# A change to a kernel

A Trainium2 kernel in raw Bass. Each change is traced through the code before it is run; then its result is given, and at the end why.

## The inputs

From the reference program:

~~~python
kernel_name = 'mk_adj_resnorm_d2_adj_r2_0a8c50'
~~~

The reference program's inputs, by name, type and shape:

~~~text
x: float32 [8, 1024, 512]
adj: float32 [8, 1024, 1024]
L0_gnn_mean_relation: float32 [4]
L0_gnn_precision_relation: float32 [4]
L0_gnn_W: float32 [4, 128, 512]
L1_gnn_router_w: float32 [512, 4]
L1_gnn_router_b: float32 [4]
L1_gnn_expert_w: float32 [4, 512, 512]
L1_gnn_bn_gamma: float32 [4, 512]
L1_gnn_bn_beta: float32 [4, 512]
~~~

## The kernel

This version passes the check below. Parts that the changes do not touch are left out, as marked.

~~~python
from contextlib import ExitStack
import concourse.bass as bass
from concourse import mybir
ALU = mybir.AluOpType
ACT = mybir.ActivationFunctionType
F32 = mybir.dt.float32
F16 = mybir.dt.float16
I32 = mybir.dt.int32
AX_X = mybir.AxisListType.X
P = 128
LN_EPS = 1e-5
BN_EPS = 1e-5
SUM_SCALE = 2.0 ** 60
X_SCALE = 2.0 ** 4
W0_SCALE = 2.0 ** 8
ADJ_SCALE = 2.0 ** 10
X1_SCALE = 2.0 ** 8
Z_SCALE = 2.0
W_SCALE = 2.0 ** 8
SOLO = 2
OTHERS = (0, 1, 3)
COLUMN = {0: 0, 1: 1, 3: 2, 2: 3}
ADJ_RING = 3
X_RING = 10
RING = 6
Z_LAG = 10
O_LAG = 14
def wait(eng, sem, value):
    if value > 0:
        eng.wait_ge(sem, value)
def gnn_program(nc, x, adj, mean_rel, prec_rel, w0, router_w, router_b, expert_w, gamma, beta, x1_spill,
                out_spill, w_planes, out):
    NB, NR, D = x.shape
    NK = mean_rel.shape[0]
    E = expert_w.shape[0]
    T = NR // P
    C = D // P
    G = 4
    HALF = NR // 2
    TILES = NB * T
    KW = D // NK
    LAST = TILES + O_LAG + 2
    KEPT = TILES - O_LAG - 1
    assert T == 8 and C == 4 and NK == 4 and HALF == 512 and KW == P and E == 4
    with ExitStack() as ctx:
        def sb(name, shape, dt=F32):
            return ctx.enter_context(nc.sbuf_tensor(name, shape, dt))
        def sem(name):
            return ctx.enter_context(nc.semaphore(name))
        def sems(name, n):
            return [sem(f"{name}{i}") for i in range(n)]
        adj_in = sb("adj_in", [P, ADJ_RING, NR])
        x_in = sb("x_in", [P, X_RING, D])
        adjT = sb("adjT", [P, 2, 2, T, NR], F16)
        x1p = sb("x1p", [P, 2, 2, T, D], F16)
        w_sel = sb("w_sel", [P, 2, C, D], F16)
# ... lines 57 to 65 left out
        neg_mu = sb("neg_mu", [P, NK])
        two_var = sb("two_var", [P, NK])
# ... lines 68 to 82 left out
        o_mv = sb("o_mv", [P, NB, C, 2])
        rw = sb("rw", [P, C, E])
        rb = sb("rb", [1, E])
        iota_f = sb("iota_f", [1, E])
        iota_i = sb("iota_i", [1, E], I32)
        sumT = sb("sumT", [P, C])
        sc = sb("sc", [1, E])
        sc_max = sb("sc_max", [1, 1])
        sc_idx = sb("sc_idx", [1, 1])
        sc_int = sb("sc_int", [1, 2], I32)
        hot_row = sb("hot_row", [1, NB, E])
        hot = sb("hot", [P, NB, E])
        hot_part = sb("hot_part", [P, NB, E])
# ... lines 96 to 106 left out
        ps_t = ctx.enter_context(nc.psum_tensor("ps_t", [P, 2, 512], F32))
        ps_z = ctx.enter_context(nc.psum_tensor("ps_z", [P, 2, 512], F32))
        ps_h = ctx.enter_context(nc.psum_tensor("ps_h", [P, 2, 512], F32))
        ps_o = ctx.enter_context(nc.psum_tensor("ps_o", [P, 512], F32))
        ps_s = ctx.enter_context(nc.psum_tensor("ps_s", [P, 512], F32))
        tot = ps_t[:].rearrange("p a n -> p (a n)")
        adj_landed, x_landed = sems("adj_landed", ADJ_RING), sems("x_landed", X_RING)
        adj_turned, x_turned = sems("adj_turned", 2), sems("x_turned", 2)
        x1_stored, o_stored = sems("x1_stored", X_RING // 2), sems("o_stored", 2)
        w_landed, w0_landed = sem("w_landed"), sem("w0_landed")
        experts_landed, planes_stored = sems("experts_landed", E), sem("planes_stored")
        gauss_landed, router_landed, bn_landed = sem("gauss_landed"), sem("router_landed"), sem("bn_landed")
        pe_h, pe_z, pe_o = (sem(f"pe_{k}") for k in ("h", "z", "o"))
# ... lines 120 to 122 left out
        act_w0 = sem("act_w0")
        act_bn, act_relu, act_lnv2, act_rstd2, act_out = (sem(f"act_{k}") for k in ("bn", "relu", "lnv2", "rstd2", "out"))
        dve_tot, dve_ws, dve_rest, dve_y, dve_stat, dve_mv = (
            sem(f"dve_{k}") for k in ("tot", "ws", "rest", "y", "stat", "mv"))
        dve_z, dve_ostat, dve_omv, dve_sumT = (sem(f"dve_{k}") for k in ("z", "ostat", "omv", "sumT"))
        dve_routing, dve_route, dve_alpha, dve_const = (sem(f"dve_{k}") for k in ("routing", "route", "alpha", "const"))
        dve_w0, dve_wlo, dve_bn = sem("dve_w0"), sem("dve_wlo"), sem("dve_bn")
        dve_y2, dve_stat2, dve_mv2 = (sem(f"dve_{k}") for k in ("y2", "stat2", "mv2"))
        pool_const, pool_whi, pool_nmr = sem("pool_const"), sem("pool_whi"), sem("pool_nmr")
        pool_half, pool_var, pool_rstd = sem("pool_half"), sem("pool_var"), sem("pool_rstd")
        pool_as, pool_ah, pool_al = (sem(f"pool_{k}") for k in ("as", "ah", "al"))
        pool_xs, pool_xh, pool_xl = (sem(f"pool_{k}") for k in ("xs", "xh", "xl"))
        pool_neg, pool_x1, pool_1h, pool_1l = (sem(f"pool_{k}") for k in ("neg", "x1", "1h", "1l"))
        o_back, x1_back, y_stored = (sems(name, RING) for name in ("o_back", "x1_back", "y_stored"))
        xT, x_cut = x_turn[:, 0], x_turn[:, 1]
        def flat(tensor, names):
            return tensor.rearrange(f"p {names} -> p ({names})")
        PART = T * D // 2
# ... lines 141 to 144 left out
        def part(whole, i, at=0):
            return whole[:, at + i * PART:at + (i + 1) * PART]
        def parts(whole, i):
            return [part(whole, i), part(whole, i + 1)]
        FIRST_KEPT = (TILES - T) % X_RING
# ... lines 150 to 164 left out
            [h.rearrange("p (t n) -> p t n", t=G) for h in y] for y in y_areas[1:]]
        bn_a = o_stage[:, 1, 0:2 * NB * C * E]
        def o_chunk(i, k):
            return o_buf[i][k // 2][:, k % 2, :]
        def y_row(i, t):
            return y_buf[i][t // G][:, t % G, :]
        expert_in = flat(adjT[:, 1], "h t n").bitcast(F32).rearrange("p (e n) -> p e n", e=E)
        plane_buf = [flat(x1p[:, 1], "h t n").rearrange("p (e a n) -> p e a n", e=2, a=2),
                     flat(zT[:], "a h c n").rearrange("p (e a n) -> p e a n", e=2, a=2)]
        def planes(e):
            return plane_buf[e // 2][:, e % 2]
        w0_banks = [ps_z[:, 0, :], ps_z[:, 1, :], ps_o[:], ps_s[:]]
        w0_in = wgt_flat[:, 3 * NR:3 * NR + NK * D].rearrange("p (k d) -> p k d", k=NK)
        ps_y = [ps_t[:, 0, :], ps_t[:, 1, :], ps_h[:, 0, :], ps_h[:, 1, :]]
        def batch_of(n):
            return NB - 1 - n if n < 2 else n - 2
        def landed(sems_, n):
            return sems_[n % RING], n // RING * 32 + (32 if n % RING else 0)
        def second_bank(u):
            return u > KEPT and u % 2 == 1
        def ps_out(u):
            return ps_t[:, 0, :] if second_bank(u) else ps_o[:]
        def out_unit(u):
            half, k = u % T // G, u % G
            if u >= KEPT:
                return o_chunk(0 if u // T == NB - 1 else 1, k)[:, half * HALF:(half + 1) * HALF]
            return o_stage[:, k % 2, :]
        BN_VAR, BN_DONE = 12, 19
        block = ctx.enter_context(nc.Block())
        @block.sync
        def _(sp):
            sp.dma_start(neg_mu[:], mean_rel.rearrange("(o k) -> o k", o=1).broadcast_to([P, NK])).then_inc(gauss_landed, 16)
            sp.dma_start(two_var[:], prec_rel.rearrange("(o k) -> o k", o=1).broadcast_to([P, NK])).then_inc(gauss_landed, 16)
            adj_tiles = adj.rearrange("b (t p) n -> (b t) p n", p=P)
            x_tiles = x.rearrange("b (t p) n -> (b t) p n", p=P)
            x1_pairs = x1_spill.rearrange("b (g t p) n -> (b g) p t n", t=2, p=P)
            def load_adj(m):
                wait(sp, act_solo, m - ADJ_RING + 1)
                sp.dma_start(adj_in[:, m % ADJ_RING, :], adj_tiles[m]).then_inc(adj_landed[m % ADJ_RING], 16)
            def load_x(m):
                if m >= X_RING:
                    pair = (m - X_RING) // 2
                    sp.wait_ge(x1_stored[pair % 5], 16 * (pair // 5 + 1))
                    sp.wait_ge(pool_1l, m - X_RING + 1)
                sp.dma_start(x_in[:, m % X_RING, :], x_tiles[m]).then_inc(x_landed[m % X_RING], 16)
            def turn_adj(m):
                b, t = m // T, m % T
                if m == T:
                    sp.wait_ge(dve_wlo, E)
                if t == 0:
                    wait(sp, pe_z, (b - 2) * T + G)
                if t == G:
                    wait(sp, pe_z, (b - 2) * T + T)
                sp.wait_ge(pool_al, m + 1)
                sp.dma_start_transpose(adjT[:, b % 2, :, :, t * P:(t + 1) * P].rearrange("p h t n -> p (h t) n"),
                                       flat(adj_cut[:, m % 2], "h n")).then_inc(adj_turned[m % 2], 16)
            def turn_x(m):
                wait(sp, pe_h, m - 1)
                sp.wait_ge(pool_xl, m + 1)
                sp.dma_start_transpose(xT[:, m % 2].rearrange("p h c n -> p (h c) n"),
                                       flat(x_cut[:, m % 2], "h c n")).then_inc(x_turned[m % 2], 16)
            load_adj(0)
            load_x(0)
            sp.dma_start(w0_in, w0.rearrange("n o d -> o n d")).then_inc(w0_landed, 16)
            load_adj(1)
            load_x(1)
            load_x(2)
            turn_adj(0)
            turn_x(0)
            sp.dma_start(rw[:], router_w.rearrange("(c p) e -> p c e", p=P)).then_inc(router_landed, 16)
            sp.dma_start(rb[:], router_b.rearrange("(o e) -> o e", o=1)).then_inc(router_landed, 16)
            turn_x(1)
            for n in range(LAST):
                b, u = n // T, n - O_LAG
# ... lines 239 to 247 left out
                if u % T == 0 and 0 <= u < TILES:
# ... lines 249 to 251 left out
                    if u == 0:
                        sp.wait_ge(planes_stored, 16 * E)
                    e = sp.value_load(sc_int[0:1, m % 2:m % 2 + 1], min_val=0, max_val=E - 1)
                    sp.dma_start(w_sel[:], w_planes[e]).then_inc(w_landed, 16)
                if n + 1 < TILES:
                    turn_adj(n + 1)
                if 0 <= u - 1 < KEPT:
                    half, k = (u - 1) % T // G, (u - 1) % G
                    sp.wait_ge(act_o, u)
                    dst = out_spill.rearrange("b (c p) n -> b c p n", p=P)[(u - 1) // T, k, :, half * HALF:(half + 1) * HALF]
                    sp.dma_start(dst, o_stage[:, k % 2, :]).then_inc(o_stored[k % 2], 16)
                if n + 2 < TILES:
                    turn_x(n + 2)
                if n < E:
                    sp.dma_start(expert_in[:, n, :].rearrange("p (c k) -> p c k", c=C),
                                 expert_w.rearrange("e (c p) k -> e p c k", p=P)[n]).then_inc(experts_landed[n], 16)
                if 2 <= n < 2 + E:
                    sp.wait_ge(dve_wlo, n - 1)
                    sp.dma_start(w_planes[n - 2].rearrange("p a c k -> p a (c k)"), planes(n - 2)).then_inc(planes_stored, 16)
                if n == 7:
                    with nc.allow_non_contiguous_dma("two small transposed tables"):
                        for k in range(C):
                            sp.dma_start(gamT[:, :, k], gamma[:, k * P:(k + 1) * P].rearrange("e p -> p e")).then_inc(bn_landed, 16)
                            sp.dma_start(betT[:, :, k], beta[:, k * P:(k + 1) * P].rearrange("e p -> p e")).then_inc(bn_landed, 16)
            def fetch_o(n):
                i, b = n % RING, batch_of(n)
                if n == 1:
                    sp.wait_ge(o_stored[0], KEPT // 2 * 16 + 16)
                    sp.wait_ge(dve_ws, NK * (TILES - 1))
                    for half in (slice(0, HALF // 2), slice(HALF // 2, HALF)):
                        sp.dma_start(o_chunk(i, 0)[:, half], out_spill[b, 0:P, half]).then_inc(o_back[i], 16)
                elif 1 < n < NB:
                    if n < RING:
                        sp.wait_ge(pe_z, TILES - T if n == 2 else TILES)
                        if n == 5:
                            sp.wait_ge(pe_h, TILES)
# ... lines 288 to 296 left out
            def store_y(n):
                for g in range(2):
                    sp.wait_ge(act_out, n * T + (g + 1) * G)
                    dst = out.rearrange("b (g t p) n -> b g p t n", g=2, p=P)[batch_of(n), g]
                    sp.dma_start(dst, y_buf[n % RING][g]).then_inc(y_stored[n % RING], 16)
# ... lines 302 to 327 left out
        def _(pool):
            g = nc.gpsimd
            def cut_adj(m):
                tile, cut = adj_in[:, m % ADJ_RING, :], adj_cut[:, m % 2]
                pool.wait_ge(adj_landed[m % ADJ_RING], 16 * (m // ADJ_RING + 1))
                g.tensor_scalar(tile, tile, ADJ_SCALE, 1.0, ALU.mult, ALU.mult).then_inc(pool_as, 1)
                pool.wait_ge(pool_as, m + 1)
                wait(pool, adj_turned[m % 2], 16 * (m // 2))
                g.tensor_scalar(cut[:, 0, :], tile, 1.0, 1.0, ALU.mult, ALU.mult).then_inc(pool_ah, 1)
                pool.wait_ge(pool_ah, m + 1)
                g.tensor_tensor(cut[:, 1, :], tile, cut[:, 0, :], ALU.subtract).then_inc(pool_al, 1)
            def cut_x(m):
                tile, cut = x_in[:, m % X_RING, :], x_cut[:, m % 2].rearrange("p h c n -> p h (c n)")
                pool.wait_ge(x_landed[m % X_RING], 16 * (m // X_RING + 1))
                g.tensor_scalar(tile, tile, X_SCALE, 1.0, ALU.mult, ALU.mult).then_inc(pool_xs, 1)
                pool.wait_ge(pool_xs, m + 1)
                wait(pool, x_turned[m % 2], 16 * (m // 2))
                g.tensor_scalar(cut[:, 0, :], tile, 1.0, 1.0, ALU.mult, ALU.mult).then_inc(pool_xh, 1)
                pool.wait_ge(pool_xh, m + 1)
                g.tensor_tensor(cut[:, 1, :], tile, cut[:, 0, :], ALU.subtract).then_inc(pool_xl, 1)
            def norm_pair(p):
                pool.wait_ge(pool_half, 1)
                pool.wait_ge(dve_mv, 2 * p + 2)
                g.tensor_scalar(rstd[:, p % 2, :], y_mv[:, p % 2, :, 1], X1_SCALE ** -2, LN_EPS * (X_SCALE / X1_SCALE) ** 2,
                                ALU.mult, ALU.add).then_inc(pool_var, 1)
                pool.wait_ge(pool_var, p + 1)
                g.tensor_tensor(rstd[:, p % 2, :], rstd[:, p % 2, :], minus_half[:], ALU.pow).then_inc(pool_rstd, 1)
                g.tensor_scalar(neg_mean[:, p % 2, :], y_mv[:, p % 2, :, 0], -1.0, 1.0, ALU.mult, ALU.mult).then_inc(pool_neg, 1)
                pool.wait_ge(pool_neg, p + 1)
                pool.wait_ge(pool_rstd, p + 1)
                for m in (2 * p, 2 * p + 1):
                    b, t = m // T, m % T
                    row = x_in[:, m % X_RING, :]
                    g.tensor_scalar(row, row, neg_mean[:, p % 2, m % 2:m % 2 + 1], rstd[:, p % 2, m % 2:m % 2 + 1],
                                    ALU.add, ALU.mult).then_inc(pool_x1, 1)
                    pool.wait_ge(pool_x1, m + 1)
                    if t == 0:
                        wait(pool, pe_z, (b - 1) * T)
                        if b == 1:
                            pool.wait_ge(planes_stored, 16 * E)
                    g.tensor_scalar(x1p[:, b % 2, 0, t, :], row, 1.0, 1.0, ALU.mult, ALU.mult).then_inc(pool_1h, 1)
                    pool.wait_ge(pool_1h, m + 1)
                    g.tensor_tensor(x1p[:, b % 2, 1, t, :], row, x1p[:, b % 2, 0, t, :], ALU.subtract).then_inc(pool_1l, 1)
            g.memset(minus_half[:], -0.5).then_inc(pool_half, 1)
            g.memset(ident[:], 0.0).then_inc(pool_const, 1)
            pool.wait_ge(pool_const, 1)
            g.affine_select(out=ident[:], in_=ident[:], compare_op=ALU.not_equal, fill=1.0, base=0,
                            pattern=[[-1, P]], channel_multiplier=1).then_inc(pool_const, 1)
            g.iota(iota_i[:], pattern=[[1, E]], base=0, channel_multiplier=0).then_inc(pool_const, 1)
            cut_adj(0)
            cut_x(0)
            cut_x(1)
            for n in range(TILES + 4):
                if n + 1 < TILES:
                    cut_adj(n + 1)
                if n + 2 < TILES:
                    cut_x(n + 2)
                if n < E:
                    pool.wait_ge(experts_landed[n], 16)
                    g.tensor_scalar(planes(n)[:, 0, :], expert_in[:, n, :], W_SCALE, 1.0, ALU.mult,
                                    ALU.mult).then_inc(pool_whi, 1)
                if n % 2 == 1 and 0 <= n - 3 < TILES:
                    norm_pair((n - 3) // 2)
            for n in range(NB):
                for h in range(2):
                    r = n % 2 * 2 + h
                    pool.wait_ge(act_rstd2, 2 * n + h + 1)
                    wait(pool, act_out, (n - 2) * T + h * G + G)
                    g.tensor_tensor(r_nmr[:, r, :], r_mv[:, r, :, 0], r_std[:, r, :], ALU.mult).then_inc(pool_nmr, 1)
                    pool.wait_ge(pool_nmr, 4 * n + 2 * h + 1)
                    g.tensor_scalar(r_nmr[:, r, :], r_nmr[:, r, :], -1.0, 1.0, ALU.mult, ALU.mult).then_inc(pool_nmr, 1)
        @block.scalar
        def _(act):
            s = nc.scalar
            s.preload_act_table_set("natural_log_exp_and_others")
            act.wait_ge(dve_alpha, 2)
            s.activation(root_sq[:], two_var[:], ACT.Ln).then_inc(act_root, 1)
            act.wait_ge(act_root, 1)
            s.activation(root[:], root_sq[:], ACT.Exp, scale=-0.5).then_inc(act_root, 1)
            act.wait_ge(dve_const, 3)
            spread = [act.alloc_register(f"spread{k}") for k in range(NK)]
            for k in range(NK):
                act.reg_load(spread[k], root_sq[0:1, k:k + 1].bitcast(I32))
            def square(n, k, to):
                s.activation(to, adj_in[:, n % ADJ_RING, :], ACT.Square, bias=neg_mu[:, k:k + 1],
                             scale=spread[k]).then_inc(act_sq, 1)
            def weigh_others(n):
                act.wait_ge(act_sq, NK * n + NK - 1)
                w = flat(wgt[:, n % 2], "k n")
                s.activation(w, w, ACT.Exp, scale=-1.0).then_inc(act_w, 1)
            def weigh_solo(n):
                act.wait_ge(act_sq, NK * n + NK)
                wait(act, dve_ws, NK * n - 1)
                s.activation(tot, adj_in[:, n % ADJ_RING, :], ACT.Exp, scale=-1.0).then_inc(act_solo, 1)
            def sum_reciprocal(m):
                act.wait_ge(dve_tot, 3 * m + 3)
                s.activation(tot, tot, ACT.Ln, scale=SUM_SCALE).then_inc(act_ln, 1)
                act.wait_ge(act_ln, m + 1)
                s.activation(tot, tot, ACT.Exp, scale=-1.0).then_inc(act_rec, 1)
            for n in range(LAST):
                if n < TILES:
                    act.wait_ge(pool_as, n + 1)
                    wait(act, dve_ws, NK * (n - 1))
                    if n == 1:
                        act.wait_ge(pe_w0, C)
                    for j, k in enumerate(OTHERS):
                        square(n, k, wgt[:, n % 2, j, :])
                u = n - Z_LAG - 1
                if 0 <= u < TILES:
                    half, k = u % T // G, u % G
                    act.wait_ge(pe_z, u + 1)
                    if k == 0:
                        wait(act, pe_o, u - G)
                    if u == 0:
                        act.wait_ge(planes_stored, 16 * E)
                    s.activation(zT[:, 0, half, k, :], ps_z[:, u % 2, :], ACT.Copy,
                                 scale=Z_SCALE / (ADJ_SCALE * X1_SCALE)).then_inc(act_z, 1)
                u = n - O_LAG - 1
                if 0 <= u < TILES:
                    k = u % G
                    act.wait_ge(pe_o, u + 1)
                    if u >= KEPT:
                        act.wait_ge(dve_ws, NK * (TILES if u // T == NB - 1 else TILES - 1))
                        for j in range(2):
                            act.wait_ge(adj_turned[j], 16 * TILES // 2)
                    else:
                        wait(act, o_stored[k % 2], u // 2 * 16)
                        wait(act, dve_ostat, u - 1)
                    s.activation(out_unit(u), ps_out(u), ACT.Copy, scale=1.0 / (Z_SCALE * W_SCALE)).then_inc(act_o, 1)
                if 0 <= n - 1 < TILES:
                    sum_reciprocal(n - 1)
# ... lines 459 to 463 left out
                if n == 0:
                    for c in range(C):
                        act.wait_ge(pe_w0, c + 1)
                        s.activation(w0T[:, 0, c, :], w0_banks[c], ACT.Copy, scale=W0_SCALE).then_inc(act_w0, 1)
            act.wait_ge(dve_bn, BN_VAR)
            s.activation(e_lnv[:], e_sq[:], ACT.Ln, bias=eps_bn).then_inc(act_bn, 1)
            act.wait_ge(act_bn, 1)
            s.activation(e_scale[:], e_lnv[:], ACT.Exp, scale=-0.5).then_inc(act_bn, 1)
            act.wait_ge(dve_bn, BN_DONE)
            def relu(n, chunks):
                i, b = n % RING, batch_of(n)
                if chunks[0] == 0:
                    wait(act, act_o, TILES if n < 2 else 0)
                    wait(act, *landed(o_back, n))
                pieces = [slice(0, NR)]
# ... lines 479 to 481 left out
                for piece in pieces:
                    for k in chunks:
                        s.activation(o_chunk(i, k)[:, piece], o_chunk(i, k)[:, piece], ACT.Relu,
                                     bias=b_bias[:, b, k:k + 1], scale=b_scale[:, b, k:k + 1]).then_inc(act_relu, 1)
            def scales(n, h):
                r = n % 2 * 2 + h
                act.wait_ge(dve_mv2, n * T + (h + 1) * G)
                s.activation(r_var[:, r, :], r_mv[:, r, :, 1], ACT.Ln, bias=eps_out).then_inc(act_lnv2, 1)
                act.wait_ge(act_lnv2, 2 * n + h + 1)
                s.activation(r_std[:, r, :], r_var[:, r, :], ACT.Exp, scale=-0.5).then_inc(act_rstd2, 1)
            def norm(n, h, rows):
                r = n % 2 * 2 + h
                act.wait_ge(pool_nmr, 4 * n + 2 * h + 2)
                for t in rows:
                    row = y_row(n % RING, h * G + t)
                    s.activation(row, row, ACT.Identity, bias=r_nmr[:, r, t:t + 1],
                                 scale=r_std[:, r, t:t + 1]).then_inc(act_out, 1)
            for n in range(NB + 2):
                if n < NB:
# ... lines 501 to 514 left out
        def _(dve):
# ... lines 516 to 519 left out
            v.memset(eps_out, LN_EPS * X1_SCALE ** 2)
            dve.wait_ge(gauss_landed, 32)
            v.tensor_tensor(two_var[:], two_var[:], two_var[:], ALU.mult).then_inc(dve_alpha, 1)
            dve.wait_ge(dve_alpha, 1)
            v.tensor_scalar(two_var[:], two_var[:], 1e-14, 2.0, ALU.add, ALU.mult).then_inc(dve_alpha, 1)
            dve.wait_ge(act_root, 2)
            v.tensor_tensor(root_sq[:], root[:], root[:], ALU.mult).then_inc(dve_alpha, 1)
            dve.wait_ge(dve_alpha, 3)
            v.tensor_tensor(root_sq[:], root_sq[:], two_var[:], ALU.mult).then_inc(dve_alpha, 1)
            dve.wait_ge(dve_alpha, 4)
            v.tensor_scalar(root_sq[:], root_sq[:], -0.5, 1.5, ALU.mult, ALU.add).then_inc(dve_alpha, 1)
            dve.wait_ge(dve_alpha, 5)
            v.tensor_tensor(root[:], root[:], root_sq[:], ALU.mult).then_inc(dve_const, 1)
            dve.wait_ge(dve_const, 1)
            v.scalar_tensor_tensor(out=neg_mu[:], in0=neg_mu[:], scalar=-1.0, in1=root[:],
                                   op0=ALU.mult, op1=ALU.mult).then_inc(dve_const, 1)
            v.tensor_scalar(root_sq[:], root[:], 1.0 / ADJ_SCALE, None, ALU.mult).then_inc(dve_const, 1)
            def split_w0():
                for c in range(C):
                    dve.wait_ge(act_w0, c + 1)
                    v.scalar_tensor_tensor(out=w0T[:, 1, c, :], in0=w0_banks[c], scalar=W0_SCALE, in1=w0T[:, 0, c, :],
                                           op0=ALU.mult, op1=ALU.subtract).then_inc(dve_w0, 1)
                dve.wait_ge(router_landed, 32)
                dve.wait_ge(pool_const, 3)
                v.tensor_copy(iota_f[:], iota_i[:]).then_inc(dve_w0, 1)
            done = [0]
            def then(ins):
                done[0] += 1
                ins.then_inc(dve_bn, 1)
                dve.wait_ge(dve_bn, done[0])
            def expert_shares():
                dve.wait_ge(pe_hot, 1)
                then(v.tensor_copy(hot[:], ps_s[:, 64:64 + NB * E].rearrange("p (b e) -> p b e", b=NB)))
                then(v.tensor_reduce(e_cnt[:], hot[:].rearrange("p b e -> p e b"), AX_X, ALU.add))
                then(v.tensor_scalar(e_cnt[:], e_cnt[:], 1.0 / NR, None, ALU.max))
                then(v.reciprocal(e_cnt[:], e_cnt[:]))
                for b in range(NB):
                    last = v.tensor_tensor(hot_part[:, b, :], hot[:, b, :], e_cnt[:], ALU.mult)
                then(last)
                dve.wait_ge(bn_landed, 16 * 2 * C)
                v.tensor_scalar(betT[:], betT[:], X1_SCALE, None, ALU.mult)
                then(v.tensor_scalar(gamT[:], gamT[:], X1_SCALE, None, ALU.mult))
            def route(n, k):
                if n % T != 4 or not 0 < n // T <= NB:
                    return
                b = n // T - 1
                if k == 0:
                    dve.wait_ge(pe_score, b + 1)
                    step = v.scalar_tensor_tensor(out=sc[:], in0=ps_s[0:1, 8:8 + E], scalar=1.0 / (NR * X1_SCALE),
                                                  in1=rb[:], op0=ALU.mult, op1=ALU.add)
                else:
                    dve.wait_ge(dve_routing, 5 * b + k)
                if k == 1:
                    step = v.reduce_max(sc_max[:], sc[:], AX_X)
                if k == 2:
                    step = v.tensor_scalar(sc[:], sc[:], sc_max[0:1, 0:1], float(E), ALU.is_lt, ALU.mult)
                if k == 3:
                    step = v.tensor_tensor(sc[:], sc[:], iota_f[:], ALU.add)
                if k == 4:
                    step = v.tensor_reduce(sc_idx[:], sc[:], AX_X, ALU.min)
                if k < 5:
                    step.then_inc(dve_routing, 1)
                else:
                    v.tensor_copy(sc_int[0:1, b % 2:b % 2 + 1], sc_idx[:])
                    v.tensor_scalar(hot_row[:, b, :], iota_f[:], sc_idx[0:1, 0:1], None,
                                    ALU.is_equal).then_inc(dve_route, 1)
            def low_z(u):
                dve.wait_ge(act_z, u + 1)
                half, k = u % T // G, u % G
                v.scalar_tensor_tensor(out=zT[:, 1, half, k, :], in0=ps_z[:, u % 2, :],
                                       scalar=Z_SCALE / (ADJ_SCALE * X1_SCALE), in1=zT[:, 0, half, k, :],
                                       op0=ALU.mult, op1=ALU.subtract).then_inc(dve_z, 1)
            def y_stats(m):
                dve.wait_ge(dve_y, m + 1)
                v.bn_stats(y_stat[:, m % 2, :], x_in[:, m % X_RING, :]).then_inc(dve_stat, 1)
            def y_mean_var(m):
                dve.wait_ge(dve_stat, m + 1)
                wait(dve, pool_x1, m // 2 * 2 - 2)
                v.memset(pad, 0.0)
                v.bn_aggr(y_mv[:, m // 2 % 2, m % 2, :], y_stat[:, m % 2, :]).then_inc(dve_mv, 1)
            def o_stats(u):
                b, half, k = u // T, u % T // G, u % G
                dve.wait_ge(act_o, u + 1)
                v.bn_stats(o_stat[:, b % 2, k, half, :], out_unit(u)).then_inc(dve_ostat, 1)
                if half == 1 and k == 3:
                    dve.wait_ge(dve_ostat, u + 1)
                    v.memset(pad, 0.0)
                    for c in range(C):
                        last = v.bn_aggr(o_mv[:, b, c, :], o_stat[:, b % 2, c, :, :].rearrange("p h s -> p (h s)"))
                    last.then_inc(dve_omv, 1)
            def row_sums(m):
                dve.wait_ge(act_rec, m + 1)
                for j in range(NK - 1):
                    v.scalar_tensor_tensor(out=wgt[:, m % 2, j, :], in0=wgt[:, m % 2, j, :],
                                           scalar=SUM_SCALE / W0_SCALE, in1=tot, op0=ALU.mult, op1=ALU.mult,
                                           accum_out=wsum[:, m % 2, j:j + 1]).then_inc(dve_ws, 1)
                    route(m + 1, j)
                dve.wait_ge(dve_ws, NK * m + NK - 1)
                v.tensor_reduce(rest[:], wsum[:, m % 2, 0:NK - 1], AX_X, ALU.add).then_inc(dve_rest, 1)
                dve.wait_ge(dve_rest, m + 1)
                v.tensor_scalar(wsum[:, m % 2, NK - 1:NK], rest[:], -1.0, NR / W0_SCALE,
                                ALU.mult, ALU.add).then_inc(dve_ws, 1)
                route(m + 1, 3)
            def weighted(m):
                dve.wait_ge(pe_h, m + 1)
                dve.wait_ge(pool_xl, m + 1)
                dve.wait_ge(dve_ws, NK * m + NK)
                row = x_in[:, m % X_RING, :]
                for k in range(NK):
                    f = slice(k * KW, (k + 1) * KW)
                    last = v.scalar_tensor_tensor(out=row[:, f], in0=ps_h[:, m % 2, f],
                                                  scalar=wsum[:, m % 2, COLUMN[k]:COLUMN[k] + 1],
                                                  in1=row[:, f], op0=ALU.mult, op1=ALU.add)
                    if k % 2 == 0:
                        route(m + 1, 4 + k // 2)
                last.then_inc(dve_y, 1)
            def sums(n):
                dve.wait_ge(act_w, n + 1)
                dve.wait_ge(act_solo, n + 1)
                for j in range(NK - 1):
                    wait(dve, dve_tot, 3 * n + j if j else 0)
                    v.tensor_tensor(tot, tot, wgt[:, n % 2, j, :], ALU.add).then_inc(dve_tot, 1)
            for n in range(LAST):
                if 0 <= n - 2 < TILES:
                    y_stats(n - 2)
                if 0 <= n - Z_LAG - 1 < TILES:
                    low_z(n - Z_LAG - 1)
                if 0 <= n - 2 < TILES:
                    y_mean_var(n - 2)
                if 0 <= n - O_LAG - 1 < TILES:
                    o_stats(n - O_LAG - 1)
                if 1 <= n <= E:
                    e = n - 1
                    dve.wait_ge(pool_whi, e + 1)
                    v.scalar_tensor_tensor(out=planes(e)[:, 1, :], in0=expert_in[:, e, :], scalar=W_SCALE,
                                           in1=planes(e)[:, 0, :], op0=ALU.mult, op1=ALU.subtract).then_inc(dve_wlo, 1)
                if n % T == 3 and 0 < n // T <= NB:
                    b = n // T - 1
                    dve.wait_ge(pe_mean, b + 1)
                    v.tensor_copy(sumT[:], ps_s[:, 0:C]).then_inc(dve_sumT, 1)
                    dve.wait_ge(dve_sumT, 2 * b + 1)
                    v.tensor_tensor(sumT[:], sumT[:], ps_s[:, C:2 * C], ALU.add).then_inc(dve_sumT, 1)
                if 0 <= n - 1 < TILES:
                    row_sums(n - 1)
                    weighted(n - 1)
                else:
                    for k in range(6):
                        route(n, k)
                if n < TILES:
                    sums(n)
                if n == 0:
                    split_w0()
                if n == TILES + 6:
# ... lines 673 to 706 left out
            def tail_stats(j):
                dve.wait_ge(dve_y2, j + 1)
                wait(dve, dve_mv2, j - 1)
                v.bn_stats(y_stat[:, j % 2, :], y_row(j // T % RING, j % T)).then_inc(dve_stat2, 1)
            def tail_mean_var(j):
                n, t = j // T, j % T
                dve.wait_ge(dve_stat2, j + 1)
                if t % G == 0:
                    wait(dve, act_out, (n - 2) * T + t + G)
                if j == NB * T - 1:
                    dve.wait_ge(dve_mv2, j)
                v.memset(pad, 0.0)
                v.bn_aggr(r_mv[:, n % 2 * 2 + t // G, t % G, :], y_stat[:, j % 2, :]).then_inc(dve_mv2, 1)
            dve.wait_ge(pool_1l, TILES)
            dve.wait_ge(dve_mv, TILES)
            for j in range(NB * T + 2):
                if j < NB * T:
# ... lines 724 to 727 left out
                    dve.wait_ge(pe_back, j + 1)
                    v.tensor_tensor(row, ps_y[t % 4], row, ALU.add).then_inc(dve_y2, 1)
                if 0 <= j - 1 < NB * T:
                    tail_stats(j - 1)
# ... lines 732 to 734 left out
        def _(pe):
            te = nc.tensor
            PRODUCTS = ((0, 0), (0, 1), (1, 0))
            pe.wait_ge(pool_const, 2)
            pe.wait_ge(w0_landed, 16)
            for c in range(C):
                for n in range(NK):
                    last = te.transpose(w0_banks[c][:, n * P:(n + 1) * P], w0_in[:, n, c * P:(c + 1) * P], ident[:])
                last.then_inc(pe_w0, 1)
            pe.wait_ge(dve_w0, C + 1)
            def mean(b, half):
                for c in range(C):
                    for t in range(half * G, (half + 1) * G):
                        for side in range(2):
                            at = half * C + c
                            last = te.matmul(ps_s[:, at:at + 1], x1p[:, b % 2, side, t, c * P:(c + 1) * P], ones_h[:, 0:1],
                                             start=(t % G + side == 0), stop=(t % G == G - 1 and side == 1))
                return last
            def h_product(n):
                pe.wait_ge(x_turned[n % 2], 16 * (n // 2 + 1))
                wait(pe, dve_y, n - 1)
                for c in range(C):
                    for i, (left, right) in enumerate(PRODUCTS):
                        last = te.matmul(ps_h[:, n % 2, :], xT[:, n % 2, left, c, :], w0T[:, right, c, :],
                                         start=(c + i == 0), stop=(c == C - 1 and i == 2))
                last.then_inc(pe_h, 1)
            def z_product(u):
                b, half, k = u // T, u % T // G, u % G
                if u % T == 0:
                    pe.wait_ge(pool_1l, u + T)
                    mean(b, 1).then_inc(pe_mean, 1)
                    for j in range(2):
                        pe.wait_ge(adj_turned[j], 16 * (u + T) // 2)
                wait(pe, dve_z, u - 1)
                for t in range(T):
                    for i, (left, right) in enumerate(PRODUCTS):
# ... lines 771 to 774 left out
            def o_product(u):
                half, k = u % T // G, u % G
                if u % T == 0:
                    pe.wait_ge(w_landed, 16 * (u // T + 1))
                if k == 0:
                    pe.wait_ge(dve_z, u + G)
                if second_bank(u):
                    pe.wait_ge(dve_ws, NK * TILES)
                wait(pe, act_o, u - 1 if u > KEPT + 1 else u)
                for c in range(C):
                    for i, (left, right) in enumerate(PRODUCTS):
# ... lines 786 to 788 left out
            for n in range(LAST):
                if n % T == 4 and 0 < n // T <= NB:
                    b = n // T - 1
                    pe.wait_ge(dve_sumT, 2 * b + 2)
                    for c in range(C):
                        last = te.matmul(ps_s[0:1, 8:8 + E], sumT[:, c:c + 1], rw[:, c, :],
                                         start=(c == 0), stop=(c == C - 1))
                    last.then_inc(pe_score, 1)
                if n == TILES + 5:
                    pe.wait_ge(dve_route, NB)
                    te.matmul(ps_s[:, 64:64 + NB * E], ones[0:1, :], hot_row[:].rearrange("o b e -> o (b e)"),
                              start=True, stop=True).then_inc(pe_hot, 1)
# ... lines 801 to 822 left out
_INS = ['x', 'adj', 'L0_gnn_mean_relation', 'L0_gnn_precision_relation', 'L0_gnn_W', 'L1_gnn_router_w',
        'L1_gnn_router_b', 'L1_gnn_expert_w', 'L1_gnn_bn_gamma', 'L1_gnn_bn_beta']
def kernel(**inputs):
# ... lines 826 to 831 left out
    for name in _INS:
        a = _np.ascontiguousarray(inputs[name])
        arrays[f"in_{name}_dram"] = a
        args.append(nc.dram_tensor(f"in_{name}_dram", a.shape, _mybir.dt.from_np(a.dtype), kind="ExternalInput").ap())
    nb, rows, width = inputs['x'].shape
    x1_spill = nc.dram_tensor("x1_spill", (nb, rows, width), F32, kind="Internal").ap()
    out_spill = nc.dram_tensor("out_spill", (nb, width, rows), F32, kind="Internal").ap()
    out = nc.dram_tensor("out_0_dram", (nb, rows, width), F32, kind="ExternalOutput").ap()
    experts, _, wide = inputs['L1_gnn_expert_w'].shape
    w_planes = nc.dram_tensor("w_planes", (experts, 128, 2, width // 128, wide), _mybir.dt.float16, kind="Internal").ap()
# ... lines 842 to 845 left out
~~~

## The check

Each version is built for the chip and then run in the instruction-level simulator with its race detector on. The run must end, and the outputs must be finite and agree with the reference within bounds. A version can fail by a data race, a semaphore race, a deadlock, NaN or inf, wrong values, a read of memory that it has not written, or a refusal by the build. The simulator fills memory that was never written with NaN and refuses most reads of bytes that still belong to an earlier tile.

## Change 1, to the kernel above

~~~diff
--- before.py
+++ after.py
@@ -86,7 +86,7 @@
         iota_f = sb("iota_f", [1, E])
         iota_i = sb("iota_i", [1, E], I32)
         sumT = sb("sumT", [P, C])
-        sc = sb("sc", [1, E])
+        sc_rank = sb("sc_rank", [1, E])
         sc_max = sb("sc_max", [1, 1])
         sc_idx = sb("sc_idx", [1, 1])
         sc_int = sb("sc_int", [1, 2], I32)
@@ -110,6 +110,7 @@
         ps_o = ctx.enter_context(nc.psum_tensor("ps_o", [P, 512], F32))
         ps_s = ctx.enter_context(nc.psum_tensor("ps_s", [P, 512], F32))
         tot = ps_t[:].rearrange("p a n -> p (a n)")
+        sc, sc_place = ps_s[0:1, 16:16 + E], ps_s[0:1, 24:24 + E]
         adj_landed, x_landed = sems("adj_landed", ADJ_RING), sems("x_landed", X_RING)
         adj_turned, x_turned = sems("adj_turned", 2), sems("x_turned", 2)
         x1_stored, o_stored = sems("x1_stored", X_RING // 2), sems("o_stored", 2)
@@ -128,7 +129,7 @@
         dve_routing, dve_route, dve_alpha, dve_const = (sem(f"dve_{k}") for k in ("routing", "route", "alpha", "const"))
         dve_w0, dve_wlo, dve_bn = sem("dve_w0"), sem("dve_wlo"), sem("dve_bn")
         dve_y2, dve_stat2, dve_mv2 = (sem(f"dve_{k}") for k in ("y2", "stat2", "mv2"))
-        pool_const, pool_whi, pool_nmr = sem("pool_const"), sem("pool_whi"), sem("pool_nmr")
+        act_whi, pool_const, pool_nmr = sem("act_whi"), sem("pool_const"), sem("pool_nmr")
         pool_half, pool_var, pool_rstd = sem("pool_half"), sem("pool_var"), sem("pool_rstd")
         pool_as, pool_ah, pool_al = (sem(f"pool_{k}") for k in ("as", "ah", "al"))
         pool_xs, pool_xh, pool_xl = (sem(f"pool_{k}") for k in ("xs", "xh", "xl"))
@@ -168,11 +169,16 @@
             return o_buf[i][k // 2][:, k % 2, :]
         def y_row(i, t):
             return y_buf[i][t // G][:, t % G, :]
-        expert_in = flat(adjT[:, 1], "h t n").bitcast(F32).rearrange("p (e n) -> p e n", e=E)
+        early_in = flat(adjT[:, 1], "h t n").bitcast(F32).rearrange("p (e n) -> p e n", e=E)
+        late_in = flat(w_sel[:], "a c n").bitcast(F32)
         plane_buf = [flat(x1p[:, 1], "h t n").rearrange("p (e a n) -> p e a n", e=2, a=2),
                      flat(zT[:], "a h c n").rearrange("p (e a n) -> p e a n", e=2, a=2)]
         def planes(e):
             return plane_buf[e // 2][:, e % 2]
+        def expert_in(e):
+            return early_in[:, e, :] if e < E - 1 else late_in
+        def expert_half(i):
+            return i // 2, slice(i % 2 * C * D // 2, (i % 2 + 1) * C * D // 2)
         w0_banks = [ps_z[:, 0, :], ps_z[:, 1, :], ps_o[:], ps_s[:]]
         w0_in = wgt_flat[:, 3 * NR:3 * NR + NK * D].rearrange("p (k d) -> p k d", k=NK)
         ps_y = [ps_t[:, 0, :], ps_t[:, 1, :], ps_h[:, 0, :], ps_h[:, 1, :]]
@@ -193,8 +199,6 @@
         block = ctx.enter_context(nc.Block())
         @block.sync
         def _(sp):
-            sp.dma_start(neg_mu[:], mean_rel.rearrange("(o k) -> o k", o=1).broadcast_to([P, NK])).then_inc(gauss_landed, 16)
-            sp.dma_start(two_var[:], prec_rel.rearrange("(o k) -> o k", o=1).broadcast_to([P, NK])).then_inc(gauss_landed, 16)
             adj_tiles = adj.rearrange("b (t p) n -> (b t) p n", p=P)
             x_tiles = x.rearrange("b (t p) n -> (b t) p n", p=P)
             x1_pairs = x1_spill.rearrange("b (g t p) n -> (b g) p t n", t=2, p=P)
@@ -210,7 +214,7 @@
             def turn_adj(m):
                 b, t = m // T, m % T
                 if m == T:
-                    sp.wait_ge(dve_wlo, E)
+                    sp.wait_ge(dve_wlo, 2 * (E - 1))
                 if t == 0:
                     wait(sp, pe_z, (b - 2) * T + G)
                 if t == G:
@@ -223,12 +227,16 @@
                 sp.wait_ge(pool_xl, m + 1)
                 sp.dma_start_transpose(xT[:, m % 2].rearrange("p h c n -> p (h c) n"),
                                        flat(x_cut[:, m % 2], "h c n")).then_inc(x_turned[m % 2], 16)
+            def load_expert(e):
+                sp.dma_start(expert_in(e).rearrange("p (c k) -> p c k", c=C),
+                             expert_w.rearrange("e (c p) k -> e p c k", p=P)[e]).then_inc(experts_landed[e], 16)
             load_adj(0)
             load_x(0)
             sp.dma_start(w0_in, w0.rearrange("n o d -> o n d")).then_inc(w0_landed, 16)
             load_adj(1)
             load_x(1)
             load_x(2)
+            load_expert(0)
             turn_adj(0)
             turn_x(0)
             sp.dma_start(rw[:], router_w.rearrange("(c p) e -> p c e", p=P)).then_inc(router_landed, 16)
@@ -262,12 +270,12 @@
                     sp.dma_start(dst, o_stage[:, k % 2, :]).then_inc(o_stored[k % 2], 16)
                 if n + 2 < TILES:
                     turn_x(n + 2)
-                if n < E:
-                    sp.dma_start(expert_in[:, n, :].rearrange("p (c k) -> p c k", c=C),
-                                 expert_w.rearrange("e (c p) k -> e p c k", p=P)[n]).then_inc(experts_landed[n], 16)
-                if 2 <= n < 2 + E:
-                    sp.wait_ge(dve_wlo, n - 1)
-                    sp.dma_start(w_planes[n - 2].rearrange("p a c k -> p a (c k)"), planes(n - 2)).then_inc(planes_stored, 16)
+                if n in (0, 2, 4):
+                    load_expert(n // 2 + 1)
+                if n in (3, 5, 7, 9):
+                    e = (n - 3) // 2
+                    sp.wait_ge(dve_wlo, 2 * e + 2)
+                    sp.dma_start(w_planes[e].rearrange("p a c k -> p a (c k)"), planes(e)).then_inc(planes_stored, 16)
                 if n == 7:
                     with nc.allow_non_contiguous_dma("two small transposed tables"):
                         for k in range(C):
@@ -382,10 +390,6 @@
                     cut_adj(n + 1)
                 if n + 2 < TILES:
                     cut_x(n + 2)
-                if n < E:
-                    pool.wait_ge(experts_landed[n], 16)
-                    g.tensor_scalar(planes(n)[:, 0, :], expert_in[:, n, :], W_SCALE, 1.0, ALU.mult,
-                                    ALU.mult).then_inc(pool_whi, 1)
                 if n % 2 == 1 and 0 <= n - 3 < TILES:
                     norm_pair((n - 3) // 2)
             for n in range(NB):
@@ -399,6 +403,8 @@
         @block.scalar
         def _(act):
             s = nc.scalar
+            act.dma_start(two_var[:], prec_rel.rearrange("(o k) -> o k", o=1).broadcast_to([P, NK])).then_inc(gauss_landed, 16)
+            act.dma_start(neg_mu[:], mean_rel.rearrange("(o k) -> o k", o=1).broadcast_to([P, NK])).then_inc(gauss_landed, 16)
             s.preload_act_table_set("natural_log_exp_and_others")
             act.wait_ge(dve_alpha, 2)
             s.activation(root_sq[:], two_var[:], ACT.Ln).then_inc(act_root, 1)
@@ -432,6 +438,10 @@
                         act.wait_ge(pe_w0, C)
                     for j, k in enumerate(OTHERS):
                         square(n, k, wgt[:, n % 2, j, :])
+                if 1 <= n <= 2 * E:
+                    e, part_ = expert_half(n - 1)
+                    act.wait_ge(experts_landed[e], 16)
+                    s.activation(planes(e)[:, 0, part_], expert_in(e)[:, part_], ACT.Copy, scale=W_SCALE).then_inc(act_whi, 1)
                 u = n - Z_LAG - 1
                 if 0 <= u < TILES:
                     half, k = u % T // G, u % G
@@ -541,7 +551,8 @@
                                            op0=ALU.mult, op1=ALU.subtract).then_inc(dve_w0, 1)
                 dve.wait_ge(router_landed, 32)
                 dve.wait_ge(pool_const, 3)
-                v.tensor_copy(iota_f[:], iota_i[:]).then_inc(dve_w0, 1)
+                v.tensor_scalar(iota_f[:], iota_i[:], 1.0 / E, None, ALU.mult).then_inc(dve_w0, 1)
+                v.tensor_scalar(sc_place, iota_i[:], 1.0 / E, None, ALU.mult).then_inc(dve_w0, 1)
             done = [0]
             def then(ins):
                 done[0] += 1
@@ -565,23 +576,22 @@
                 b = n // T - 1
                 if k == 0:
                     dve.wait_ge(pe_score, b + 1)
-                    step = v.scalar_tensor_tensor(out=sc[:], in0=ps_s[0:1, 8:8 + E], scalar=1.0 / (NR * X1_SCALE),
+                    step = v.scalar_tensor_tensor(out=sc, in0=ps_s[0:1, 8:8 + E], scalar=1.0 / (NR * X1_SCALE),
                                                   in1=rb[:], op0=ALU.mult, op1=ALU.add)
                 else:
-                    dve.wait_ge(dve_routing, 5 * b + k)
+                    dve.wait_ge(dve_routing, 4 * b + k)
                 if k == 1:
-                    step = v.reduce_max(sc_max[:], sc[:], AX_X)
+                    step = v.reduce_max(sc_max[:], sc, AX_X)
                 if k == 2:
-                    step = v.tensor_scalar(sc[:], sc[:], sc_max[0:1, 0:1], float(E), ALU.is_lt, ALU.mult)
+                    step = v.scalar_tensor_tensor(out=sc_rank[:], in0=sc, scalar=sc_max[0:1, 0:1], in1=iota_f[:],
+                                                  op0=ALU.is_lt, op1=ALU.add)
                 if k == 3:
-                    step = v.tensor_tensor(sc[:], sc[:], iota_f[:], ALU.add)
-                if k == 4:
-                    step = v.tensor_reduce(sc_idx[:], sc[:], AX_X, ALU.min)
-                if k < 5:
+                    step = v.tensor_reduce(sc_idx[:], sc_rank[:], AX_X, ALU.min)
+                if k < 4:
                     step.then_inc(dve_routing, 1)
                 else:
-                    v.tensor_copy(sc_int[0:1, b % 2:b % 2 + 1], sc_idx[:])
-                    v.tensor_scalar(hot_row[:, b, :], iota_f[:], sc_idx[0:1, 0:1], None,
+                    v.tensor_scalar(sc_int[0:1, b % 2:b % 2 + 1], sc_idx[:], float(E), None, ALU.mult)
+                    v.tensor_scalar(hot_row[:, b, :], sc_place, sc_idx[0:1, 0:1], None,
                                     ALU.is_equal).then_inc(dve_route, 1)
             def low_z(u):
                 dve.wait_ge(act_z, u + 1)
@@ -630,8 +640,8 @@
                     last = v.scalar_tensor_tensor(out=row[:, f], in0=ps_h[:, m % 2, f],
                                                   scalar=wsum[:, m % 2, COLUMN[k]:COLUMN[k] + 1],
                                                   in1=row[:, f], op0=ALU.mult, op1=ALU.add)
-                    if k % 2 == 0:
-                        route(m + 1, 4 + k // 2)
+                    if k == 1:
+                        route(m + 1, 4)
                 last.then_inc(dve_y, 1)
             def sums(n):
                 dve.wait_ge(act_w, n + 1)
@@ -648,11 +658,11 @@
                     y_mean_var(n - 2)
                 if 0 <= n - O_LAG - 1 < TILES:
                     o_stats(n - O_LAG - 1)
-                if 1 <= n <= E:
-                    e = n - 1
-                    dve.wait_ge(pool_whi, e + 1)
-                    v.scalar_tensor_tensor(out=planes(e)[:, 1, :], in0=expert_in[:, e, :], scalar=W_SCALE,
-                                           in1=planes(e)[:, 0, :], op0=ALU.mult, op1=ALU.subtract).then_inc(dve_wlo, 1)
+                if 1 <= n <= 2 * E:
+                    e, part_ = expert_half(n - 1)
+                    dve.wait_ge(act_whi, n)
+                    v.scalar_tensor_tensor(out=planes(e)[:, 1, part_], in0=expert_in(e)[:, part_], scalar=W_SCALE,
+                                           in1=planes(e)[:, 0, part_], op0=ALU.mult, op1=ALU.subtract).then_inc(dve_wlo, 1)
                 if n % T == 3 and 0 < n // T <= NB:
                     b = n // T - 1
                     dve.wait_ge(pe_mean, b + 1)
@@ -663,7 +673,7 @@
                     row_sums(n - 1)
                     weighted(n - 1)
                 else:
-                    for k in range(6):
+                    for k in range(5):
                         route(n, k)
                 if n < TILES:
                     sums(n)
@@ -741,7 +751,7 @@
                 for n in range(NK):
                     last = te.transpose(w0_banks[c][:, n * P:(n + 1) * P], w0_in[:, n, c * P:(c + 1) * P], ident[:])
                 last.then_inc(pe_w0, 1)
-            pe.wait_ge(dve_w0, C + 1)
+            pe.wait_ge(dve_w0, C + 2)
             def mean(b, half):
                 for c in range(C):
                     for t in range(half * G, (half + 1) * G):
~~~

### Trace

1. Hunks in order.
- `sc` leaves SBUF and becomes `ps_s[0:1, 16:20]`. `sc_place` is `ps_s[0:1, 24:28]`. `sc_rank` takes the old 16-byte SBUF slot.
- `pool_whi` is replaced by `act_whi`.
- `expert_in` becomes a function: experts 0–2 in `adjT[:, 1]`, expert 3 in `w_sel`. `expert_half` cuts an expert into two halves of 1024.
- The two gauss DMAs move from SP to ACT.
- `turn_adj(8)` waits `dve_wlo` 6. Expert loads move to before `turn_adj(0)` and to n = 0, 2, 4. Plane stores move to n = 3, 5, 7, 9.
- Pool's high-plane block goes. ACT does it in halves at n = 1..8.
- `split_w0` gains a write, and PE waits `C + 2`.
- `route` shrinks to k = 0..4 with 4 `dve_routing` counts a batch.
- DVE low planes run in halves at n = 1..8.

2. Shapes. `w_sel` holds 2·4·512 fp16 = 8192 bytes, which is 2048 fp32 = C·D. A slice of `early_in` is a quarter of 32768 bytes, also 2048 fp32. `planes(e)` is [P, 2, 2048], and halves 0:1024 and 1024:2048 fit. The sizes agree.

3. Who fills the expert data before ACT reads it? ACT at n = 1 and 2 waits `experts_landed[0]` at 16, at n = 3, 4 expert 1, at 5, 6 expert 2, at 7, 8 expert 3. SP issues them before the loop and at n = 0, 2, 4, each with its own semaphore. The Trainium skill's DMA page says the full 16 means that all data has landed. DVE reads the same half after `dve.wait_ge(act_whi, n)`, and ACT increments once per trip, so value n names exactly half n-1. No read precedes its write.

4. Could `adjT[:, 1]` be overwritten early? Its first transpose is `turn_adj(8)`, at SP n = 7, behind `dve_wlo` 6. Six increments are the halves of experts 0, 1 and 2, and each DVE read follows the ACT read of that half through `act_whi`. Expert 3 is not there, so 6 is the right constant.

5. `w_sel` now has an early tenant. The next printed writer is `sp.dma_start(w_sel[:], w_planes[e])` at u = 0, n = 14, behind `planes_stored` 64. The fourth store waits `dve_wlo` 8, after both halves of expert 3 are read. PE reads `w_sel` only after `w_landed`. That closes the reuse on the printed lines; some aliases in lines 141–164 are left out.

6. Stores: n = 3, 5, 7, 9 give e = 0..3 and waits 2, 4, 6, 8. Both low halves, and through `act_whi` both high halves, precede each store. The next writers of the plane memory are Pool on `x1p[:, 1]` at m = 8, ACT on `zT[:, 0]` at u = 0 and, behind `act_z`, DVE's `low_z` on `zT[:, 1]`. Pool and ACT keep `planes_stored` 64.

7. Does the later last store cause a cycle? Pool meets the wait at n = 11 (pair 4, m = 8); ACT meets it at n = 11. SP needs `dve_wlo` 8 at n = 9, from DVE trip 8, which needs ACT trip 8. ACT trip 8 needs `pool_as` 9, from Pool's `cut_adj(8)` at n = 7, and `dve_ws` 28, from `row_sums(6)` in DVE trip 7. DVE trip 8's `y_mean_var(6)` wants `pool_x1` 4, from pair 1 at Pool n = 5. At SP n = 9, `turn_x(11)` wants `pe_h` 10, whose `h_product(9)` wants `dve_y` 8, from `weighted(7)` in DVE trip 8; `turn_adj(10)` wants `pool_al` 11, from Pool n = 9. Nothing there needs Pool or ACT trip 11. Lines 239–247 are left out; the printed `load_x(10)` needs only `pool_1l` 1.

8. ACT against DVE in one trip: DVE trip n waits ACT's half n, placed after squares that need DVE trip n-1. ACT trip 1 also needs `pe_w0` 4 and expert 0, loaded before SP's first transposes. No cycle appears.

9. Gauss loads: ACT issues both before its first wait, and DVE waits 32, the sum of both. Order between the two is not relied on. The tables are still written before `two_var` and `neg_mu` are read, since DVE alone touches them first and ACT follows `dve_alpha` and `dve_const`.

10. Operand rules for `route`. k = 0 reads one PSUM tensor (`ps_s`, columns 8:12) and SBUF `rb`. k = 1 reads `sc` alone. k = 2 has `sc` with SBUF `iota_f` and a pointer scalar. k = 4 has `sc_place` with SBUF `sc_idx`. The skill's PSUM page allows VectorE one PSUM tensor input and 4-byte writes, so all are legal.

11. Does `sc_place` survive? Its bank is first `w0_banks[3]`, filled by transposes. ACT and DVE have read that bank before the write, by `act_w0` 4 and DVE queue order. PE waits `dve_w0` 6, which counts 4 + `iota_f` + `sc_place`, so no PE write overlaps it. Later printed matmuls use columns 0:8, 8:12 and 64 upward. A starting matmul clears bits over the bank, not data, as that page states. Columns 24:28 persist.

12. Bank collision between DVE's new accesses and PE on `ps_s`? Batch b routes in DVE trip 8(b+1)+4. PE's score is done by `pe_score`. The next PE writer is `mean(b+1, 0)`, whose call is left out, but it reads tile 8(b+1)+3. That tile's `x1p` needs Pool's pair, hence `dve_mv` 8(b+1)+4, incremented in DVE trip 8(b+1)+5. That trip's `y_stats` waits the `dve_y` of `last`, which follows `route(m + 1, 4)` on the same in-order queue. For the last batch, `pe_hot` waits `dve_route` NB, set by the final `sc_place` reader. `mean(b, 1)` comes at n = 8b+10, before `sumT` and score. The order holds.

13. Values: rank is (score < max) + i/4. The winner gives i/4 ≤ 0.75 and losers at least 1, so the minimum is idx/4, exact. Times 4 gives the integer; `sc_place` equality gives the hot row. Waits 4b+1..4b+4 match four increments. k = 0..2 and 3 run in `row_sums`, 4 once in `weighted`; the last batch uses `range(5)`. `sc_int` still precedes the increment of `dve_route` on DVE.

14. Weights: the high plane is fp16 of 256·w by ACT, and the low plane subtracts that stored value, so the pair still sums to 256·w up to the low plane's own fp16 rounding, whatever the high plane's rounding.

15. No fault is found. The riskiest new access is `sc`/`sc_place` in the bank PE shares, closed by `dve_y` → `y_stats` → `dve_mv` → Pool → `mean`, and by `pe.wait_ge(dve_w0, C + 2)` at the start. The forecast is a pass, with the left-out aliases as the remaining doubt.

Verdict before the run: it passes the check (chance of passing: 86 in 100).

### Result

The version failed with a data race.

~~~text
RaceCondition: Single-core race (core 0)
WRITE(ps_s) without proper synchronization with prior op READ(ps_s) which is DVE instruction #19, but this WRITE is only synchronized with DVE instructions through #14.
Prior Instruction I-4376 : DVE TensorScalarPtr wait:S[act_w0]>=4 out=[dt.float16@w0T_set+3584:[[4096, 128], [1, 512]]] in=[dt.float32@ps_s_set:[[512, 128], [1, 512]], 256, dt.float16@w0T_set+1536:[[4096, 128], [1, 512]]] op0=AluOpType.mult reverse0=False op1=AluOpType.subtract reverse1=False apply_transpose=False is_tensor_scalar_addr=False is_scalar_tensor_tensor=True is_tensor_tensor_scan=False negate_second_output=False  update:S[dve_w0]++1
Current Instruction I-4380 : DVE TensorScalarPtr out=[dt.float32@ps_s_set+24:[[512, 1], [1, 4]]] in=[dt.int32@iota_i_set:[[4, 1], [1, 4]], 0.25] op0=AluOpType.mult reverse0=False op1=AluOpType.bypass reverse1=False apply_transpose=False is_tensor_scalar_addr=False is_scalar_tensor_tensor=False is_tensor_tensor_scan=False negate_second_output=False  update:S[dve_w0]++1
~~~

## Trying a fix

The current instruction is the new write of `sc_place`, four fp32 elements at `ps_s_set+24`. The prior one is the fourth subtraction in `split_w0`, DVE instruction #19, which reads all 512 columns of `w0_banks[3]`, which is `ps_s`, after `act_w0` 4. Columns 24:28 lie inside that read. The waits between them are `router_landed` 32 and `pool_const` 3, and neither follows the read, so DVE is known complete only through #14. Queue order alone does not order the two. The added `v.tensor_scalar(sc_place, ...)` line set the race off; its predecessor wrote only SBUF. The repair must wait for the fourth subtraction's increment, `dve_w0` at C. Placed before the `iota_f` write, the wait leaves both later increments ordered after it. The printed `sc` accesses already wait on `dve_routing`.

~~~diff
--- before.py
+++ after.py
@@ -552,4 +552,5 @@
                 dve.wait_ge(router_landed, 32)
                 dve.wait_ge(pool_const, 3)
+                dve.wait_ge(dve_w0, C)
                 v.tensor_scalar(iota_f[:], iota_i[:], 1.0 / E, None, ALU.mult).then_inc(dve_w0, 1)
                 v.tensor_scalar(sc_place, iota_i[:], 1.0 / E, None, ALU.mult).then_inc(dve_w0, 1)
~~~

`dve_w0` reaches C = 4 exactly when the fourth subtraction has finished, so its read of `ps_s` precedes the write of `sc_place`. The wait needs only work already issued on DVE and cannot close a cycle. PE still counts 4 + 2 increments. ACT's read of the bank is covered by `act_w0` 4. What remains is a second fault hidden behind this early one, likely in left-out aliases of `w_sel` or in the `mean` call that shares `ps_s`. Chance of passing: 88 in 100.

The patched version passed the check.

The pass confirms that waiting for the fourth subtraction removes the race; the patched version was not run on a chip. The patch cures the fault and keeps the whole change, but also holds the `iota_f` write. The bytes of that write did not need the wait. The cause says the `sc` accesses wait on `dve_routing`; for k = 0 the line is `dve.wait_ge(pe_score, b + 1)`. The forecast's doubt about `w_sel` aliases and the `mean` call rested on left-out lines.

## Why change 1 failed

The rule comes from the message: a DVE write must be synchronized with an earlier DVE read of the same PSUM bytes, and queue order alone does not count. Before the change, DVE's place after `split_w0`'s reads wrote only `iota_f`, in SBUF, so nothing there needed such a wait.

The failing version was not run on a chip either, so harm there is not shown.

The trace in hindsight. Step 11 went wrong. It reached the right pair of accesses and closed it with "ACT and DVE have read that bank before the write, by `act_w0` 4 and DVE queue order". The `act_w0` wait orders ACT's reads; for DVE's own fourth read the step took queue order for completion.

The code showed the gap: that read's own completion signal is `.then_inc(dve_w0, 1)`, and no DVE wait on `dve_w0` stood before `sc_place`. The kernel waits on DVE's own semaphores elsewhere, as in `dve.wait_ge(dve_alpha, 1)`.

Step 15's "No fault is found" is therefore false: it named this bank as the riskiest access but credited only PE's wait and the later chain. Step 12 is a different case, since DVE waits there on the `dve_y` of a later instruction in its queue before Pool and PE go on. The columns that `mean` writes are also not those that `route` uses, but both lie in one bank and quadrant, so that order is needed all the same.

Step 7 has a smaller error that did not bear on this failure. It says that the printed `load_x(10)` needs only `pool_1l` 1, but the code first waits for `x1_stored[0]` at 16, and the store that raises it is in left-out lines.

To carry over. When a change makes an engine write PSUM bytes that the same engine has read, look for a wait that is ordered after that read has finished, such as one on the semaphore that the read increments. Queue order alone does not satisfy this checker, and neither does a wait on another engine's semaphore whose increment does not itself follow that read.
